# A change to a kernel

A Trainium2 kernel in raw Bass. Each change is traced through the code before it is run; then its result is given, and at the end why.

## The inputs

From the reference program:

~~~python
kernel_name = 'mk_dlrm_tower_d1_rec_r8_b570c2'
~~~

The reference program's inputs, by name, type and shape:

~~~text
dense_ctx: float32 [1024, 16]
ids: int32 [1024, 40]
tbl_0: float32 [125000, 16]
tbl_1: float32 [125000, 16]
tbl_2: float32 [1000, 16]
tbl_3: float32 [125000, 16]
tbl_4: float32 [1250, 16]
tbl_5: float32 [125000, 16]
tbl_6: float32 [125000, 16]
tbl_7: float32 [12500, 16]
tbl_8: float32 [1000, 16]
tbl_9: float32 [12500, 16]
tbl_10: float32 [12500, 16]
tbl_11: float32 [1000, 16]
tbl_12: float32 [125000, 16]
tbl_13: float32 [12500, 16]
tbl_14: float32 [125000, 16]
tbl_15: float32 [125000, 16]
tbl_16: float32 [125000, 16]
tbl_17: float32 [1250, 16]
tbl_18: float32 [1250, 16]
tbl_19: float32 [1000, 16]
tbl_20: float32 [125000, 16]
tbl_21: float32 [1250, 16]
tbl_22: float32 [1000, 16]
tbl_23: float32 [1250, 16]
tbl_24: float32 [1250, 16]
tbl_25: float32 [125000, 16]
tbl_26: float32 [12500, 16]
tbl_27: float32 [12500, 16]
tbl_28: float32 [1250, 16]
tbl_29: float32 [125000, 16]
tbl_30: float32 [125000, 16]
tbl_31: float32 [125000, 16]
tbl_32: float32 [1000, 16]
tbl_33: float32 [1250, 16]
tbl_34: float32 [12500, 16]
tbl_35: float32 [1000, 16]
tbl_36: float32 [1000, 16]
tbl_37: float32 [1000, 16]
tbl_38: float32 [1000, 16]
tbl_39: float32 [1000, 16]
W_top1: float32 [400, 512]
b_top1: float32 [512]
W_top2: float32 [512, 256]
b_top2: float32 [256]
W_top3: float32 [256, 1]
L0_rec_k0: float32 [128, 40, 40]
L0_rec_k1: float32 [128, 128, 40]
L0_rec_k2: float32 [128, 128, 40]
~~~

## The kernel

This version passes the check below. Parts that the changes do not touch are left out, as marked.

~~~python
from contextlib import ExitStack
import concourse.bass as bass
from concourse import mybir
F32 = mybir.dt.float32
F32R = mybir.dt.float32r
I32 = mybir.dt.int32
ALU = mybir.AluOpType
ACT = mybir.ActivationFunctionType
AX = mybir.AxisListType
P = 128
M, D = 40, 16
BATCH = 1024
QC = 512
QB = QC // D
QUADS = BATCH // QB
BB = P // D
JB = QC // P
BLOCKS = QUADS * JB
TB = P // BB
PARTIES = [*((first, 2 * TB) for first in range(0, BLOCKS - 2 * TB, 2 * TB)),
           (BLOCKS - 2 * TB, TB), (BLOCKS - TB, TB)]
ENDS = [first + size for first, size in PARTIES]
PARTY = max(size for first, size in PARTIES)
PARTY_OF_BLOCK = [i for i, (first, size) in enumerate(PARTIES) for k in range(size)]
MC = QC // P
CHUNKS = M // MC
M1 = M + 1
UNITS = [(0, 0, QC // 2), (0, QC // 2, QC // 2), *((n, 0, QC) for n in range(1, QUADS))]
UNIT_OF_BLOCK = [v for v, (n, at, cols) in enumerate(UNITS) for j in range(cols // P)]
UNIT_OF_QUAD = [1, *range(2, QUADS + 1)]
PACK = P // QB
EACH = M // PACK
HALF_PACK, HALF_EACH = 2 * PACK, EACH // 2
TURNS = 3
GP = TURNS * M
GROUPS = (M // 2 + 1) // TURNS
FIRST = GROUPS
ROWS = M + M // 2
HALF_ROWS = M + M // 2 + M // 10
PAIRS = ((0, 2), (2, 4), (4, 6), (6, 7))
HALF_PARTS = (0, 2, 4, 7)
NA = [5] * BLOCKS
NA[2:10:2] = [4] * 4
NA[BLOCKS - 2:] = [6, 7]
ND = [CHUNKS - n for n in NA]
YA, YD = 2, 3
RING = 8
A_LIST = [(b, a) for b in range(BLOCKS) for a in range(NA[b])]
V_LIST = [(b, c) for b in range(BLOCKS) for c in range(ND[b])]
A_AT = {chunk: i for i, chunk in enumerate(A_LIST)}
V_AT = {chunk: i for i, chunk in enumerate(V_LIST)}
SUMS_BEFORE = [sum(max(n - 1, 0) for n in NA[:b]) for b in range(BLOCKS + 1)]
AHEAD = [CHUNKS - n for n in ND]
# ... lines 54 to 56 left out
LATE_SUMS = 5
def slots():
    out, at = [], 0
    for b in range(BLOCKS):
        ahead = A_LIST[at:at + AHEAD[b]]
        at += len(ahead)
        size = max(ND[b] + len(ahead), CHUNKS)
        row, v = [], 0
        for u in range(size):
            if v < -(-(u + 1) * ND[b] // size):
                row.append(("V", b, v))
                v += 1
            elif ahead:
                row.append(("A", *ahead.pop(0)))
            else:
                row.append(None)
        assert v == ND[b] and not ahead
        out.append(row)
    assert at == len(A_LIST)
    return out
SLOTS = slots()
_times = [b + a / NA[b] for b, a in A_LIST] + [BLOCKS]
GATHERS_AT = [min((QUADS - 2) * EACH, 3 + int(_t * EACH / JB) + min(int(_t / 2), EACH - 3)) for _t in _times]
FRONT = {"first": (-24,), "pair": (-20, -13, -6, 2), "layer1": (1, 3, 5, 7, 8, 10, 11), "scalars": (17,),
         "ec": (17,), "x1_high": (12,), "x1_low": (13,), "z1": (14,)}
FRONT_OF_2 = {"first": (1,), "pair": (3, 6, 9, 11), "layer1": (9, 11, 13, 15, 17, 19, 20), "scalars": (4,),
              "ec": (5,), "x1_high": (21,), "x1_low": (22,), "z1": (23,)}
FRONT_OF_3 = {"first": (-8,), "pair": (-6, -2, 2, 6), "layer1": (1, 3, 5, 7, 8, 10, 11), "scalars": (-3,),
              "ec": (-3,), "x1_high": (12,), "x1_low": (13,), "z1": (14,)}
FRONT_OF_4 = {**FRONT, "first": (-17,), "pair": (-15, -11, -6, 2)}
FRONT_OF_HALF = {"first": ((0, 5),), "pair": ((0, 6), (0, 7), (0, 8), (0, 9)),
                 "layer1": ((0, 9), (0, 10), (0, 10), (0, 11), (0, 11), (1, 0), (1, 0)), "scalars": ((0, 8),),
                 "ec": ((0, 9),), "x1_high": ((1, 1),), "x1_low": ((1, 2),), "z1": ((1, 3),)}
FRONT_OF_1 = {"first": ((1, 8),), "pair": ((1, 9), (2, 0), (2, 1), (2, 3)),
              "layer1": ((2, 2), (2, 3), (2, 4), (2, 6), (2, 7), (2, 9), (2, 9)), "scalars": ((2, 0),),
              "ec": ((2, 1),), "x1_high": ((2, 10),), "x1_low": ((3, 0),), "z1": ((3, 2),)}
FRONTS = {2: FRONT_OF_2, 3: FRONT_OF_3, 4: FRONT_OF_4}
GB = 2
GRAMS = BLOCKS // GB
HALF = P // 2
HB = BB // 2
TURNED_AT = GB * HB * M1
MERGE_AT, MERGE_LATE_AT = 1, 4
GRAM_PLACES = [(GB * n + 3, 7) for n in range(GRAMS - 1)]
GRAM_PLACES[0:2] = (4, 6), (6, 9)
GRAM_AT = {at: n for n, at in enumerate(GRAM_PLACES)}
L3_FROM, L3_PARTS = 29, 14
Z_AFTER = L3_FROM + L3_PARTS
def chunks_after(b, u):
    ended = sum(end <= b for end in ENDS[:-1])
    return ended - 1, (b - ENDS[ended - 1] + 1) * CHUNKS + u if ended else -1
def place(name, i, v):
    if v <= 2:
        return (FRONT_OF_HALF, FRONT_OF_1)[v - 1][name][i]
    n = v - 1
    return divmod((n - 1) * JB * CHUNKS + FRONTS.get(n, FRONT)[name][i], CHUNKS)
STEPS_AT = {}
for _name in FRONT:
    for _v in range(1, len(UNITS)):
        for _i in range(len(FRONT[_name])):
            STEPS_AT.setdefault(place(_name, _i, _v), []).append((_name, _i, _v))
def grams_before(at):
    return sum(gram < at for gram in GRAM_PLACES)
def front_steps(b, u):
    return STEPS_AT.get((b, u), ())
def cin_tower(nc, e_rows, e_half, dense_t, ids, base, table, w1, b1, w2, b2, w3, k0_first, k0_second, k1_t, k2_t, out):
    B = BATCH
    H1, H2 = w1.shape[1], w2.shape[1]
    F1, F2 = H1 // P, H2 // P
    DC = dense_t.shape[0]
    with ExitStack() as ctx:
        def sb(name, shape, dt=F32):
            return ctx.enter_context(nc.sbuf_tensor(name, shape, dt))
        def shared(name, shape):
            with nc.sbuf_tensor(name, shape, F32) as tensor:
                pass
            return tensor, sb(name + "_late", shape, F32R)
        def sem(name):
            return ctx.enter_context(nc.semaphore(name))
# ... lines 136 to 139 left out
        rotated_odd, rotated_late = shared("rotated1", [P, GROUPS + 1, QC])
        rotated = [rotated_even, rotated_odd]
        k0s = sb("k0s", [GP, GROUPS, P])
        x1h = [sb(f"x1h{i}", [P, QC], F32R) for i in range(2)]
        x1l = [sb(f"x1l{i}", [P, QC], F32R) for i in range(2)]
        ec = [sb(f"ec{i}", [P, JB, M]) for i in range(4)]
# ... lines 146 to 154 left out
        x2 = [sb(f"x2{i}", [P, P]) for i in range(2 * GB)]
        mask = sb("mask", [P, BB])
        ebd = [sb(f"ebd{i}", [P, JB, BB, M1]) for i in range(2)]
        G = sb("G", [P, M1, PARTY * BB])
        k1_raw = G[:].rearrange("p m b -> p (m b)")[:, 0:M * P]
        ident = sb("ident", [P, P])
        z = [sb(f"z{i}", [P, B]) for i in range(3)]
        late = rotated[0][:].rearrange("p g c -> p (g c)")
        w1z = late[:, 0:3 * H1].rearrange("p (k n) -> p k n", k=3)
        w2s = late[:, 3 * H1:3 * H1 + F1 * H2].rearrange("p (k n) -> p k n", k=F1)
# ... lines 165 to 170 left out
        def mlp_operands(k1_part):
            sizes = (3 * H1, F1 * H2, F2, H1, B)
            ends = [sum(sizes[:n + 1]) for n in range(len(sizes))]
            rows = (P, P, P, DC, DC)
            return [k1_part[0:p, end - size:end] for p, size, end in zip(rows, sizes, ends)]
        operands = [w1z_flat, w2_flat, w3s[:], w1d, dense]
        operands_hi, operands_lo = mlp_operands(k1h), mlp_operands(k1l)
        def pieces(buffer):
            return [buffer[:, first:first + QC] for first in range(0, buffer.shape[1], QC)]
        free = [*pieces(rotated_late[:].rearrange("p g c -> p (g c)")), x1h[0][:], x1h[1][:], x1l[0][:], x1l[1][:],
                *pieces(scaled_late[:].rearrange("p r c -> p (r c)")), *pieces(k2_late[:])]
        z_hi, z_lo = ([free[6 * half + 3 * part:6 * half + 3 * part + 3] for half in range(2)] for part in range(2))
        h_hi, h_lo = ([free[12 + 6 * part:12 + 6 * part + F1], free[12 + 6 * part + F1:12 + 6 * part + F1 + F2]]
                      for part in range(2))
        G_flat = G[:].rearrange("p m b -> p (m b)")
        relu = [G_flat[:, (F1 + F2 + n) * QC:(F1 + F2 + n + 1) * QC] for n in range(3)]
        hidden = (F1, F2, 1)
        JOBS = [(half, layer, f) for half, layer in ((0, 0), (0, 1), (1, 0), (0, 2), (1, 1), (1, 2))
                for f in range(hidden[layer])]
        PARTS = [job for job in JOBS if job[1] < 2]
        y = partial[0:1, 0, :, :].rearrange("p k o -> p (k o)")
        def bank(name):
            return ctx.enter_context(nc.psum_tensor(name, [P, QC], F32))
        y_act = [bank(f"y_act{i}") for i in range(YA)]
        y_dve = [bank(f"y_dve{i}") for i in range(YD)]
        x1_ps, g_ps, f_ps = bank("x1_ps"), bank("g_ps"), bank("f_ps")
        k1_banks = [*y_act, *y_dve]
        mlp_banks = [*y_act, *y_dve, x1_ps, f_ps]
        ids_in, k0_in, k2_in, late_in = sem("ids_in"), sem("k0_in"), sem("k2_in"), sem("late_in")
        ids_first_in = sem("ids_first_in")
        k1_in = [sem(f"k1_in{part}") for part in range(CHUNKS // 2)]
        gathered = [sem(f"gathered{i}") for i in range(4)]
        stored = [sem(f"stored{i}") for i in range(3)]
        first_in = [sem(f"first_in{i}") for i in range(3)]
        groups_in = [sem(f"groups_in{i}") for i in range(2)]
        half_in = [sem(f"half_in{i}") for i in range(len(HALF_PARTS) - 1)]
        placed = [sem(f"placed{i}") for i in range(2)]
        out_done = sem("out_done")
        pool_const, ids_ready, sum_step = sem("pool_const"), sem("ids_ready"), sem("sum_step")
        scalars_turned, l1_step, ya_ready, yd_ready = (
            sem("scalars_turned"), sem("l1_step"), sem("ya_ready"), sem("yd_ready"))
        g_done, z3_done, mlp_done = sem("g_done"), sem("z3_done"), sem("mlp_done")
        k1h_ready, k1_copied, first_copied, ec_ready, x1h_ready = (
            sem("k1h_ready"), sem("k1_copied"), sem("first_copied"), sem("ec_ready"), sem("x1h_ready"))
        scaled_ready, g_out, z_out, mlp_out, split_high = (
            sem("scaled_ready"), sem("g_out"), sem("z_out"), sem("mlp_out"), sem("split_high"))
        k0_ready, k1l_ready, ebd_cleared, pair_ready = (
            sem("k0_ready"), sem("k1l_ready"), sem("ebd_cleared"), sem("pair_ready"))
        x1l_ready, z1_out, acc_step, x2_ready = sem("x1l_ready"), sem("z1_out"), sem("acc_step"), sem("x2_ready")
        split_low, h_high, h_low = sem("split_low"), sem("h_high"), sem("h_low")
        STORES, LOADS = 2, TURNS
        def lane(v, lanes):
            return lanes if v == 0 else UNITS[v][0] % lanes
        def gathered_count(v):
            n = UNITS[v][0]
            if v == 0:
                return 16 * HALF_EACH
            return 16 * (HALF_EACH if n % 3 == 0 else EACH) + 16 * EACH * (n // 3)
        def stored_count(v):
            return 16 * STORES * (1 if v == 0 else UNITS[v][0] // 2 + 1)
        def loaded_count(v):
            return 16 * LOADS * (1 if v == 0 else UNITS[v][0] // 2 + 1)
        def placed_count(n):
            return 16 * BB * (n // 2 + 1)
        def sums_count(b):
            return SUMS_BEFORE[b + 1]
        def used_count(i):
            b, a = A_LIST[i]
            return SUMS_BEFORE[b] + max(a, 1)
        def seeded_count(b):
            return MC * (V_AT[b, 0] + 1)
        def block_count(b):
            return MC * (V_AT[b, ND[b] - 1] + 1)
        LATE = 7 * 16
        K1_PARTS = CHUNKS // 2
        def e_rows_of(v):
            n, at, cols = UNITS[v]
            if v < 2:
                return e_half[v * HALF_ROWS:(v + 1) * HALF_ROWS, :]
            return e_rows[n * ROWS:(n + 1) * ROWS, :]
        def load_rows(engine, v, first_group, end_group, landed):
            n, at, cols = UNITS[v]
            for a in range(TURNS):
                dst = rotated[n % 2][a * M:(a + 1) * M, first_group:end_group, at:at + cols]
                rows = e_rows_of(v)
                row = 0 if first_group == FIRST else TURNS * first_group + a
                rows = rows[row:row + M, :]
                (down, _), (across, _) = rows.ap
                src = bass.AP(tensor=rows.tensor, offset=rows.offset,
                              ap=[[down, M], [TURNS * down, end_group - first_group], [across, cols]])
                engine.dma_start(dst, src).then_inc(landed, 16)
        block = ctx.enter_context(nc.Block())
        @block.sync
        def _(sp):
# ... lines 265 to 278 left out
            def load(v):
                n, at, cols = UNITS[v]
                sp.wait_ge(stored[lane(v, 2)], stored_count(v))
                if n >= 2:
                    sp.wait_ge(l1_step, GROUPS * (UNIT_OF_QUAD[n - 2] + 1))
                if v == 0:
                    for first, end, landed in zip(HALF_PARTS, HALF_PARTS[1:], half_in):
                        load_rows(sp, v, first, end, landed)
                else:
                    load_rows(sp, v, FIRST, FIRST + 1, first_in[lane(v, 2)])
                    load_rows(sp, v, 0, GROUPS, groups_in[lane(v, 2)])
            def place_diagonal(n):
                sp.wait_ge(ec_ready, UNIT_OF_QUAD[n] + 1)
                if n >= 2:
                    sp.wait_ge(g_done, JB // GB * (n - 1))
                for b in range(BB):
                    rows = slice(b * D, (b + 1) * D)
                    sp.dma_start(ebd[n % 2][rows, :, b, 0:M], ec[n % 4][rows, :, :]).then_inc(placed[n % 2], 16)
            ids_of = ids.rearrange("p (n g) -> p n g", g=EACH)
            sp.dma_start(ids_all[:, 0:1, :], ids_of[:, 0:1, :]).then_inc(ids_first_in, 16)
            sp.dma_start(base_sb[:], base.rearrange("p (k g) -> p k g", g=EACH)).then_inc(ids_first_in, 16)
            for part in range(K1_PARTS):
                cols = slice(part * 2 * QC, (part + 1) * 2 * QC)
                sp.dma_start(k1_raw[:, cols], k1_t[:, cols]).then_inc(k1_in[part], 16)
            sp.dma_start(k0s[:], k0_first).then_inc(k0_in, 16)
            sp.dma_start(k0b[:], k0_second).then_inc(k0_in, 16)
# ... lines 305 to 315 left out
            for n in range(QUADS):
# ... lines 317 to 321 left out
                if n == 1:
# ... lines 323 to 325 left out
                    sp.dma_start(b2s[:], b2).then_inc(late_in, 16)
            sp.wait_ge(l1_step, GROUPS * (len(UNITS) - 1))
            sp.dma_start(w1z, w1[0:3 * P, :].rearrange("(k p) n -> p k n", p=P)).then_inc(late_in, 16)
            sp.dma_start(w1d, w1[3 * P:3 * P + DC, :]).then_inc(late_in, 16)
# ... lines 330 to 334 left out
        SPLITS_OF_HALF = (len(operands_hi) + 3, len(operands_hi) + 6)
        @block.gpsimd
        def _(pool):
            def gather(n, g):
                if n >= 3 and g == 0:
                    pool.wait_ge(stored[(n - 3) % 2], stored_count(UNIT_OF_QUAD[n - 3]))
                pool.indirect_dma_start(e[n % 3][:, g * D:(g + 1) * D], None, table,
                                        bass.IndirectOffsetOnAxis(ap=ids_all[:, n, g:g + 1], axis=0))\
                    .then_inc(gathered[3 if n == 0 and g < HALF_EACH else n % 3], 16)
            nc.gpsimd.memset(mask[:], 1.0).then_inc(pool_const, 1)
            nc.gpsimd.memset(ident[:], 0.0).then_inc(pool_const, 1)
            pool.wait_ge(pool_const, 2)
            nc.gpsimd.affine_select(out=ident[:], in_=ident[:], compare_op=ALU.not_equal, fill=1.0, base=0,
                                    pattern=[[-1, P]], channel_multiplier=1).then_inc(pool_const, 1)
            nc.gpsimd.affine_select(out=mask[:], in_=mask[:], compare_op=ALU.is_ge, fill=0.0, base=0,
                                    pattern=[[-D, BB]], channel_multiplier=1).then_inc(pool_const, 1)
            pool.wait_ge(pool_const, 4)
            nc.gpsimd.affine_select(out=mask[:], in_=mask[:], compare_op=ALU.is_ge, fill=0.0, base=D - 1,
                                    pattern=[[D, BB]], channel_multiplier=-1).then_inc(pool_const, 1)
            pool.wait_ge(ids_first_in, 32)
            nc.gpsimd.tensor_tensor(ids_all[:, 0, :], ids_all[:, 0, :], base_sb[:, 0, :], ALU.add).then_inc(ids_ready, 1)
            pool.wait_ge(ids_ready, 1)
            for g in range(EACH):
                gather(0, g)
            pool.wait_ge(ids_in, 16)
            nc.gpsimd.tensor_tensor(ids_all[:, 1:QUADS, :], ids_all[:, 1:QUADS, :], base_sb[:, 1:2, :]
                                    .to_broadcast([P, QUADS - 1, EACH]), ALU.add).then_inc(ids_ready, 1)
            pool.wait_ge(ids_ready, 2)
            for g in range(EACH):
                gather(1, g)
            def add_chunk(i):
                b, a = A_LIST[i]
                pool.wait_ge(scaled_ready, i + 1)
                into = sums[:, b % 2, :]
                if a == 1:
                    if b >= 2 + LATE_SUMS:
                        pool.wait_ge(acc_step, seeded_count(b - 2))
                    elif b >= 2:
                        pool.wait_ge(x2_ready, b - 1)
                    first = scaled[:, (i - 1) % RING, :]
                else:
                    pool.wait_ge(sum_step, SUMS_BEFORE[b] + a - 1)
                    first = into
                nc.gpsimd.tensor_tensor(into, first, scaled[:, i % RING, :], ALU.add).then_inc(sum_step, 1)
            for i, (b, a) in enumerate(A_LIST):
                for q in range(GATHERS_AT[i - 1] if i else 0, GATHERS_AT[i]):
                    gather(2 + q // EACH, q % EACH)
                if a > 0:
                    add_chunk(i)
        @block.tensor
        def _(pe):
            def wait_g_ps(scalars_before, grams_before, parties_before):
                pe.wait_ge(ec_ready, scalars_before)
                if grams_before:
                    pe.wait_ge(g_out, grams_before)
                if parties_before:
                    pe.wait_ge(z_out, parties_before)
            def scalars(v):
                n, at, cols = UNITS[v]
                pe.wait_ge(first_in[lane(v, 2)], loaded_count(v))
                if v:
                    grams = grams_before(place("scalars", 0, v))
                    wait_g_ps(v, grams, sum(end < GB * grams for end in ENDS))
                for j in range(at // P, (at + cols) // P):
                    ins = nc.tensor.transpose(g_ps[:, TURNED_AT + j * M:TURNED_AT + (j + 1) * M], rotated[n % 2][0:M, FIRST, j * P:(j + 1) * P],
                                              ident[0:M, 0:M])
                ins.then_inc(scalars_turned, 1)
            def layer1(v, g):
                n, at, cols = UNITS[v]
                pe.wait_ge(pair_ready, len(PAIRS) * v + g // 2 + 1)
                if g == 0 and v:
                    pe.wait_ge(z1_out, v)
                    grams = grams_before(place("layer1", 0, v))
                    if grams:
                        pe.wait_ge(g_out, grams)
                nc.tensor.matmul(x1_ps[:, at:at + cols], k0s[:, g, :], rotated[n % 2][0:GP, g, at:at + cols],
                                 start=(g == 0), stop=(g == GROUPS - 1)).then_inc(l1_step, 1)
            def layer2(kind, b, c, met=set()):
                n, j, v = b // JB, b % JB, UNIT_OF_BLOCK[b]
                hi, lo = x1h[n % 2][:, j * P:(j + 1) * P], x1l[n % 2][:, j * P:(j + 1) * P]
                if v not in met:
                    met.add(v)
                    pe.wait_ge(x1h_ready, v + 1)
                    pe.wait_ge(x1l_ready, v + 1)
                if kind == "A":
                    i, u = A_AT[b, c], c
                    if i >= YA:
                        pe.wait_ge(scaled_ready, i - YA + 1)
                    dst, ready = y_act[i % YA], ya_ready
                else:
                    i, u = V_AT[b, c], NA[b] + c
                    if i >= YD:
                        pe.wait_ge(acc_step, MC * (i - YD + 1))
                    dst, ready = y_dve[i % YD], yd_ready
                cols = slice(u * QC, (u + 1) * QC)
                nc.tensor.matmul(dst[:], hi, k1h[:, cols], start=True, stop=False)
                nc.tensor.matmul(dst[:], hi, k1l[:, cols], start=False, stop=False)
                nc.tensor.matmul(dst[:], lo, k1h[:, cols], start=False, stop=True).then_inc(ready, 1)
            def gram(n):
                last = GB * n + GB - 1
                pe.wait_ge(x2_ready, last + 1)
                pe.wait_ge(placed[last // JB % 2], placed_count(last // JB))
                at = GRAM_PLACES[n] if n < len(GRAM_PLACES) else (BLOCKS, 0)
                wait_g_ps(1 + sum(at > place("scalars", 0, v) for v in range(1, len(UNITS))), n, PARTY_OF_BLOCK[GB * n])
                units = 1 + sum(at > place("layer1", GROUPS - 1, v) for v in range(1, len(UNITS)))
                assert units == 1 + sum(at > place("layer1", 0, v) for v in range(1, len(UNITS)))
                pe.wait_ge(z1_out, units)
                for i in range(GB):
                    b = GB * n + i
                    for half, bank in enumerate((g_ps, x1_ps)):
                        rows, samples = slice(half * HALF, (half + 1) * HALF), slice(half * HB, (half + 1) * HB)
                        ins = nc.tensor.matmul(bank[:, i * HB * M1:(i + 1) * HB * M1], x2[b % (2 * GB)][rows, :],
                                               ebd[b // JB % 2][rows, b % JB, samples, :].rearrange("p b m -> p (b m)"),
                                               start=True, stop=True)
                ins.then_inc(g_done, 1)
            def layer3(i, first_field, end_field):
                samples = PARTIES[i][1] * BB
                if first_field == 0:
                    pe.wait_ge(g_out, ENDS[i] // GB)
                    at = GRAM_PLACES[ENDS[i] // GB - 1] if ENDS[i] < BLOCKS else (BLOCKS, 0)
                    pe.wait_ge(ec_ready, 1 + sum(at >= place("scalars", 0, v) for v in range(1, len(UNITS))))
                    if i == 0:
                        pe.wait_ge(k2_in, 16)
                for m in range(first_field, end_field):
                    ins = nc.tensor.matmul(g_ps[:, 0:samples], k2[:, m * P:(m + 1) * P], G[:, m, 0:samples],
                                           start=(m == 0), stop=(m == M - 1))
                if end_field == M:
                    ins.then_inc(z3_done, 1)
            pe.wait_ge(pool_const, 5)
            scalars(0)
            pe.wait_ge(k0_ready, 1)
            for g in range(GROUPS):
                layer1(0, g)
            pe.wait_ge(k1l_ready, CHUNKS)
            for b in range(BLOCKS):
                for u, chunk in enumerate(SLOTS[b]):
                    if chunk is not None:
                        layer2(*chunk)
                    for name, i, v in front_steps(b, u):
                        if name == "scalars":
                            scalars(v)
                    if (b, u) in GRAM_AT:
                        gram(GRAM_AT[b, u])
                    party, passed = chunks_after(b, u)
                    if L3_FROM <= passed < L3_FROM + L3_PARTS:
                        layer3(party, *(M * (passed - L3_FROM + k) // L3_PARTS for k in range(2)))
                    for name, i, v in front_steps(b, u):
                        if name == "layer1":
                            layer1(v, i)
            gram(GRAMS - 1)
            layer3(len(PARTIES) - 1, 0, M)
            (w1h, w2h, w3h, w1dh, dense_h), (w1l, w2l, w3l, w1dl, dense_l) = operands_hi, operands_lo
            for done, (half, layer, f) in enumerate(JOBS):
                if done >= len(mlp_banks):
                    pe.wait_ge(mlp_out, done - len(mlp_banks) + 1)
                ps = mlp_banks[done % len(mlp_banks)][0:P if layer < 2 else 1, :]
                if layer == 0:
                    pe.wait_ge(split_low, SPLITS_OF_HALF[half])
                    cols = slice(half * QC, (half + 1) * QC)
                    factors = [(w1h[:, i * H1 + f * P:i * H1 + (f + 1) * P], w1l[:, i * H1 + f * P:i * H1 + (f + 1) * P],
                                z_hi[half][i], z_lo[half][i]) for i in range(3)]
                    factors.append((w1dh[:, f * P:(f + 1) * P], w1dl[:, f * P:(f + 1) * P],
                                    dense_h[:, cols], dense_l[:, cols]))
                else:
                    wh, wl, size = (w2h, w2l, H2) if layer == 1 else (w3h, w3l, 1)
                    width = min(P, size)
                    factors = [(wh[:, i * size + f * width:i * size + (f + 1) * width],
                                wl[:, i * size + f * width:i * size + (f + 1) * width],
                                h_hi[layer - 1][i], h_lo[layer - 1][i]) for i in range(hidden[layer - 1])]
                for i, (wh_i, wl_i, in_hi, in_lo) in enumerate(factors):
                    if layer and f == 0:
                        pe.wait_ge(h_low, PARTS.index((half, layer - 1, i)) + 1)
                    nc.tensor.matmul(ps, wh_i, in_hi, start=(i == 0), stop=False)
                    nc.tensor.matmul(ps, wl_i, in_hi, start=False, stop=False)
                    ins = nc.tensor.matmul(ps, wh_i, in_lo, start=False, stop=(i == len(factors) - 1))
                ins.then_inc(mlp_done, 1)
        @block.scalar
        def _(act):
            def copy_first(v):
                n, at, cols = UNITS[v]
                act.wait_ge(first_in[lane(v, 2)], loaded_count(v))
                if v:
                    act.wait_ge(pair_ready, len(PAIRS) * v)
                nc.scalar.copy(f_ps[0:GP, 0:cols], rotated[n % 2][0:GP, FIRST, at:at + cols]).then_inc(first_copied, 1)
            def take_scalars(v):
                n, at, cols = UNITS[v]
                act.wait_ge(scalars_turned, v + 1)
                if v and place("scalars", 0, v) in GRAM_AT:
                    act.wait_ge(g_done, GRAM_AT[place("scalars", 0, v)] + 1)
                if n >= 4:
                    act.wait_ge(acc_step, block_count(JB * (n - 3) - 1))
                    act.wait_ge(placed[n % 2], placed_count(n - 4))
                first, end = at // P, (at + cols) // P
                nc.scalar.copy(ec[n % 4][:, first:end, :], g_ps[:, TURNED_AT + first * M:TURNED_AT + end * M]
                               .rearrange("p (j m) -> p j m", m=M))\
                    .then_inc(ec_ready, 1)
            def take_x1(v):
                n, at, cols = UNITS[v]
                act.wait_ge(l1_step, GROUPS * (v + 1))
                nc.scalar.copy(x1h[n % 2][:, at:at + cols], x1_ps[:, at:at + cols]).then_inc(x1h_ready, 1)
            def scale_chunk(b, a):
                i, n, j = A_AT[b, a], b // JB, b % JB
                act.wait_ge(ya_ready, i + 1)
                if a == 0:
                    act.wait_ge(ec_ready, UNIT_OF_BLOCK[b] + 1)
                if i >= RING:
                    act.wait_ge(sum_step, used_count(i - RING))
                for k in range(MC):
                    m = a * MC + k
                    ins = nc.scalar.activation(scaled[:, i % RING, k * P:(k + 1) * P], y_act[i % YA][:, k * P:(k + 1) * P],
                                               ACT.Copy, scale=ec[n % 4][:, j, m:m + 1])
                ins.then_inc(scaled_ready, 1)
            def take_gram(n):
                act.wait_ge(g_done, n + 1)
                i = PARTY_OF_BLOCK[GB * n]
                first = (GB * n - PARTIES[i][0]) * BB
                if first == 0 and n:
                    act.wait_ge(z3_done, i)
                into = G[:, :, first:first + GB * BB].rearrange("p m (i h b) -> p h i b m", i=GB, h=2)
                for half, bank in enumerate((g_ps, x1_ps)):
                    ins = nc.scalar.copy(into[:, half], bank[:, 0:GB * HB * M1].rearrange("p (i b m) -> p i b m", i=GB, m=M1))
                ins.then_inc(g_out, 1)
            def take_z(i):
                first, size = PARTIES[i]
                samples = slice(first * BB, (first + size) * BB)
                act.wait_ge(g_out, ENDS[i] // GB)
                nc.scalar.copy(z[1][:, samples], G[:, M, 0:size * BB])
                act.wait_ge(z3_done, i + 1)
                nc.scalar.copy(z[2][:, samples], g_ps[:, 0:size * BB]).then_inc(z_out, 1)
            for part in range(CHUNKS):
                cols = slice(part * QC, (part + 1) * QC)
                act.wait_ge(k1_in[part * K1_PARTS // CHUNKS], 16)
                nc.scalar.copy(k1h[:, cols], k1_raw[:, cols]).then_inc(k1h_ready, 1)
                if part >= len(k1_banks):
                    act.wait_ge(k1l_ready, part - len(k1_banks) + 1)
                nc.scalar.copy(k1_banks[part % len(k1_banks)][:], k1_raw[:, cols]).then_inc(k1_copied, 1)
                if part == CHUNKS - 1:
                    act.wait_ge(stored[lane(0, 2)], stored_count(0))
                    load_rows(act, 0, FIRST, FIRST + 1, first_in[lane(0, 2)])
            copy_first(0)
            take_scalars(0)
            take_x1(0)
            for b in range(BLOCKS):
                for u, chunk in enumerate(SLOTS[b]):
                    if chunk is not None and chunk[0] == "A":
                        scale_chunk(*chunk[1:])
                    if (b, u) in GRAM_AT:
                        take_gram(GRAM_AT[b, u])
                    party, passed = chunks_after(b, u)
                    if passed == Z_AFTER:
                        take_z(party)
                    for name, i, v in front_steps(b, u):
                        if name == "first":
                            copy_first(v)
                        elif name == "ec":
                            take_scalars(v)
                        elif name == "x1_high":
                            take_x1(v)
            take_gram(GRAMS - 1)
            act.wait_ge(late_in, LATE)
            for source, hi in zip(operands, operands_hi):
                nc.scalar.copy(hi, source).then_inc(split_high, 1)
            act.wait_ge(z1_out, len(UNITS))
            for half in range(2):
                if half == 1:
                    take_z(len(PARTIES) - 1)
                    act.wait_ge(z_out, len(PARTIES))
                for i in range(3):
                    nc.scalar.copy(z_hi[half][i], z[i][:, half * QC:(half + 1) * QC]).then_inc(split_high, 1)
            for done, (half, layer, f) in enumerate(JOBS):
                act.wait_ge(mlp_done, done + 1)
                ps = mlp_banks[done % len(mlp_banks)]
                if layer == 2:
                    nc.scalar.copy(y[:, half * QC:(half + 1) * QC], ps[0:1, :]).then_inc(mlp_out, 1)
                    continue
                part = PARTS.index((half, layer, f))
                if part >= len(relu):
                    act.wait_ge(h_low, part - len(relu) + 1)
                bias = (b1s, b2s)[layer][:, f:f + 1]
                nc.scalar.activation(relu[part % len(relu)], ps[:], ACT.Relu, bias=bias).then_inc(mlp_out, 1)
        @block.vector
        def _(dve):
            def pair(v, i):
                n, at, cols = UNITS[v]
                first, end = PAIRS[i]
                if i == 0:
                    dve.wait_ge(first_copied, v + 1)
# ... lines 622 to 624 left out
                elif i == 0:
                    dve.wait_ge(groups_in[lane(v, 2)], loaded_count(v))
                rows = rotated[n % 2][0:GP, first:end, at:at + cols]
                own = f_ps[0:GP, 0:cols].rearrange("p (a c) -> p a c", a=1).to_broadcast([GP, end - first, cols])
                nc.vector.tensor_tensor(rows, own, rows, ALU.mult).then_inc(pair_ready, 1)
            def take_x1(v):
                n, at, cols = UNITS[v]
                dve.wait_ge(x1h_ready, v + 1)
                nc.vector.tensor_tensor(x1l[n % 2][:, at:at + cols], x1_ps[:, at:at + cols],
                                        x1h[n % 2][:, at:at + cols].bitcast(F32), ALU.subtract).then_inc(x1l_ready, 1)
            def take_z1(v):
                n, at, cols = UNITS[v]
                nc.vector.tensor_reduce(z[0][:, (n * QC + at) // D:(n * QC + at + cols) // D],
                                        x1_ps[:, at:at + cols].rearrange("p (b d) -> p b d", d=D),
                                        AX.X, ALU.add).then_inc(z1_out, 1)
            def sum_chunk(b, c):
                i, n, j = V_AT[b, c], b // JB, b % JB
                dve.wait_ge(yd_ready, i + 1)
                if c == 0:
                    dve.wait_ge(ec_ready, UNIT_OF_BLOCK[b] + 1)
                    if b >= LATE_SUMS:
                        dve.wait_ge(sum_step, sums_count(b))
# ... lines 647 to 661 left out
            def merge(b):
                dve.wait_ge(acc_step, block_count(b))
                if b >= 2 * GB:
                    dve.wait_ge(g_done, (b - 2 * GB) // GB + 1)
                if b < LATE_SUMS:
                    dve.wait_ge(sum_step, sums_count(b))
                terms = partial[:, b % 2, 0:2 * MC if b < LATE_SUMS else MC, :]
                nc.vector.tensor_reduce(x2[b % (2 * GB)][:], terms.rearrange("p k o -> p o k"), AX.X, ALU.add)\
                    .then_inc(x2_ready, 1)
# ... lines 671 to 677 left out
            for part in range(CHUNKS):
                cols = slice(part * QC, (part + 1) * QC)
                dve.wait_ge(k1h_ready, part + 1)
                dve.wait_ge(k1_copied, part + 1)
                nc.vector.tensor_tensor(k1l[:, cols], k1_banks[part % len(k1_banks)][:], k1h[:, cols].bitcast(F32),
                                        ALU.subtract).then_inc(k1l_ready, 1)
# ... lines 684 to 703 left out
            merge(BLOCKS - 1)
            dve.wait_ge(g_done, GRAMS)
            lows = list(zip(operands, operands_hi, operands_lo)) + [
                (z[i][:, half * QC:(half + 1) * QC], z_hi[half][i], z_lo[half][i]) for half in range(2) for i in range(3)]
# ... lines 708 to 710 left out
            for part, (half, layer, f) in enumerate(PARTS):
                dve.wait_ge(mlp_out, JOBS.index((half, layer, f)) + 1)
                full, hi = relu[part % len(relu)], h_hi[layer][f]
                if half:
                    dve.wait_ge(mlp_done, JOBS.index((0, layer + 1, hidden[layer + 1] - 1)) + 1)
                nc.vector.tensor_copy(hi, full).then_inc(h_high, 1)
                dve.wait_ge(h_high, part + 1)
                nc.vector.tensor_tensor(h_lo[layer][f], full, hi.bitcast(F32), ALU.subtract).then_inc(h_low, 1)
def kernel(**inputs):
# ... lines 720 to 737 left out
    first, second = [], []
# ... lines 739 to 755 left out
    ap = {k: nc.dram_tensor("in_" + k, v.shape, mybir.dt.from_np(v.dtype), kind="ExternalInput").ap()
          for k, v in arrays.items()}
    B = a["ids"].shape[0]
    out = nc.dram_tensor("out_y", (1, B), F32, kind="ExternalOutput").ap()
    e_rows = nc.dram_tensor("e_rows", (QUADS * ROWS, QC), F32, kind="Internal").ap()
    e_half = nc.dram_tensor("e_half", (2 * HALF_ROWS, QC // 2), F32, kind="Internal").ap()
# ... lines 762 to 766 left out
~~~

## The check

Each version is built for the chip and then run in the instruction-level simulator with its race detector on. The run must end, and the outputs must be finite and agree with the reference within bounds. A version can fail by a data race, a semaphore race, a deadlock, NaN or inf, wrong values, a read of memory that it has not written, or a refusal by the build. The simulator fills memory that was never written with NaN and refuses most reads of bytes that still belong to an earlier tile. The race detector takes semaphore waits and drains, with what follows from them, as order. Queue order serves between TensorE's matmuls and transposes, except in the row-tile case below; on another engine it does not order a compute instruction's write after an earlier compute instruction's read, whatever the distance. It also counts as data races, when nothing orders them, two engines on one PSUM bank and 32-partition quadrant, reads included; two matmuls from different row tiles of one tiling mode into one bank and quadrant; and two Pool instructions in which different Q7 cores both read or both write the same 16 partitions, the cores being counted from each operand's start partition. A wait on an engine's compute instruction covers its earlier compute instructions. Most reads of SBUF or PSUM bytes last written under another tensor's name are refused, padding included.

## Change 1, to the kernel above

~~~diff
--- before.py
+++ after.py
@@ -77,7 +77,7 @@
 SLOTS = slots()
 _times = [b + a / NA[b] for b, a in A_LIST] + [BLOCKS]
 GATHERS_AT = [min((QUADS - 2) * EACH, 3 + int(_t * EACH / JB) + min(int(_t / 2), EACH - 3)) for _t in _times]
-FRONT = {"first": (-24,), "pair": (-20, -13, -6, 2), "layer1": (1, 3, 5, 7, 8, 10, 11), "scalars": (17,),
+FRONT = {"first": (-22,), "pair": (-19, -13, -6, 2), "layer1": (1, 3, 5, 7, 8, 10, 11), "scalars": (17,),
          "ec": (17,), "x1_high": (12,), "x1_low": (13,), "z1": (14,)}
 FRONT_OF_2 = {"first": (1,), "pair": (3, 6, 9, 11), "layer1": (9, 11, 13, 15, 17, 19, 20), "scalars": (4,),
               "ec": (5,), "x1_high": (21,), "x1_low": (22,), "z1": (23,)}
@@ -91,16 +91,21 @@
               "layer1": ((2, 2), (2, 3), (2, 4), (2, 6), (2, 7), (2, 9), (2, 9)), "scalars": ((2, 0),),
               "ec": ((2, 1),), "x1_high": ((2, 10),), "x1_low": ((3, 0),), "z1": ((3, 2),)}
 FRONTS = {2: FRONT_OF_2, 3: FRONT_OF_3, 4: FRONT_OF_4}
-GB = 2
+GB = JB
 GRAMS = BLOCKS // GB
 HALF = P // 2
 HB = BB // 2
-TURNED_AT = GB * HB * M1
+GRAM_STEPS = [(0, 3, "f", 0), (1, 0, "x1", 0), (0, 0, "g", 0), (1, 1, "x1", 1), (0, 1, "g", 1), (1, 2, "x1", 2),
+              (0, 2, "g", 2), (1, 3, "f", 1)]
+TURNED_AT = 2 * HB * M1
+TURNED_IN_G = 4
 MERGE_AT, MERGE_LATE_AT = 1, 4
-GRAM_PLACES = [(GB * n + 3, 7) for n in range(GRAMS - 1)]
-GRAM_PLACES[0:2] = (4, 6), (6, 9)
+GRAM_PLACES = [(GB * (n + 1) + 1, 7) for n in range(GRAMS - 1)]
+GRAM_PLACES[0] = (GB + 2, 5)
 GRAM_AT = {at: n for n, at in enumerate(GRAM_PLACES)}
-L3_FROM, L3_PARTS = 29, 14
+GRAM_TAKEN_AT = {divmod(b * CHUNKS + u + later, CHUNKS): (n, part)
+                 for n, (b, u) in enumerate(GRAM_PLACES) for part, later in enumerate((0, 2, 4))}
+L3_FROM, L3_PARTS = 34, 14
 Z_AFTER = L3_FROM + L3_PARTS
 def chunks_after(b, u):
     ended = sum(end <= b for end in ENDS[:-1])
@@ -195,6 +200,10 @@
         y_dve = [bank(f"y_dve{i}") for i in range(YD)]
         x1_ps, g_ps, f_ps = bank("x1_ps"), bank("g_ps"), bank("f_ps")
         k1_banks = [*y_act, *y_dve]
+        gram_banks = {"g": g_ps, "x1": x1_ps, "f": f_ps}
+        def turned_of(v):
+            bank = g_ps if UNITS[v][0] < TURNED_IN_G else f_ps
+            return bank[:, TURNED_AT:TURNED_AT + JB * M]
         mlp_banks = [*y_act, *y_dve, x1_ps, f_ps]
         ids_in, k0_in, k2_in, late_in = sem("ids_in"), sem("k0_in"), sem("k2_in"), sem("late_in")
         ids_first_in = sem("ids_first_in")
@@ -210,6 +219,7 @@
         scalars_turned, l1_step, ya_ready, yd_ready = (
             sem("scalars_turned"), sem("l1_step"), sem("ya_ready"), sem("yd_ready"))
         g_done, z3_done, mlp_done = sem("g_done"), sem("z3_done"), sem("mlp_done")
+        f_lower_done = sem("f_lower_done")
         k1h_ready, k1_copied, first_copied, ec_ready, x1h_ready = (
             sem("k1h_ready"), sem("k1_copied"), sem("first_copied"), sem("ec_ready"), sem("x1h_ready"))
         scaled_ready, g_out, z_out, mlp_out, split_high = (
@@ -383,20 +393,20 @@
                     add_chunk(i)
         @block.tensor
         def _(pe):
-            def wait_g_ps(scalars_before, grams_before, parties_before):
-                pe.wait_ge(ec_ready, scalars_before)
-                if grams_before:
-                    pe.wait_ge(g_out, grams_before)
-                if parties_before:
-                    pe.wait_ge(z_out, parties_before)
+            def wait_turned(v, at):
+                pe.wait_ge(ec_ready, v)
+                grams = grams_before(at)
+                if grams:
+                    pe.wait_ge(g_out, grams)
+                if UNITS[v][0] >= TURNED_IN_G:
+                    pe.wait_ge(pair_ready, len(PAIRS) * (v + 1))
             def scalars(v):
                 n, at, cols = UNITS[v]
                 pe.wait_ge(first_in[lane(v, 2)], loaded_count(v))
                 if v:
-                    grams = grams_before(place("scalars", 0, v))
-                    wait_g_ps(v, grams, sum(end < GB * grams for end in ENDS))
+                    wait_turned(v, place("scalars", 0, v))
                 for j in range(at // P, (at + cols) // P):
-                    ins = nc.tensor.transpose(g_ps[:, TURNED_AT + j * M:TURNED_AT + (j + 1) * M], rotated[n % 2][0:M, FIRST, j * P:(j + 1) * P],
+                    ins = nc.tensor.transpose(turned_of(v)[:, j * M:(j + 1) * M], rotated[n % 2][0:M, FIRST, j * P:(j + 1) * P],
                                               ident[0:M, 0:M])
                 ins.then_inc(scalars_turned, 1)
             def layer1(v, g):
@@ -435,24 +445,33 @@
                 pe.wait_ge(x2_ready, last + 1)
                 pe.wait_ge(placed[last // JB % 2], placed_count(last // JB))
                 at = GRAM_PLACES[n] if n < len(GRAM_PLACES) else (BLOCKS, 0)
-                wait_g_ps(1 + sum(at > place("scalars", 0, v) for v in range(1, len(UNITS))), n, PARTY_OF_BLOCK[GB * n])
+                pe.wait_ge(ec_ready, 1 + sum(at > place("scalars", 0, v) for v in range(1, len(UNITS))
+                                             if UNITS[v][0] < TURNED_IN_G))
+                if n:
+                    pe.wait_ge(g_out, n)
+                if PARTY_OF_BLOCK[GB * n]:
+                    pe.wait_ge(z_out, PARTY_OF_BLOCK[GB * n])
                 units = 1 + sum(at > place("layer1", GROUPS - 1, v) for v in range(1, len(UNITS)))
                 assert units == 1 + sum(at > place("layer1", 0, v) for v in range(1, len(UNITS)))
                 pe.wait_ge(z1_out, units)
-                for i in range(GB):
-                    b = GB * n + i
-                    for half, bank in enumerate((g_ps, x1_ps)):
-                        rows, samples = slice(half * HALF, (half + 1) * HALF), slice(half * HB, (half + 1) * HB)
-                        ins = nc.tensor.matmul(bank[:, i * HB * M1:(i + 1) * HB * M1], x2[b % (2 * GB)][rows, :],
-                                               ebd[b // JB % 2][rows, b % JB, samples, :].rearrange("p b m -> p (b m)"),
-                                               start=True, stop=True)
+                units = 1 + sum(at > place("pair", len(PAIRS) - 1, v) for v in range(1, len(UNITS)))
+                assert units == 1 + sum(at > place("first", 0, v) for v in range(1, len(UNITS)))
+                pe.wait_ge(pair_ready, len(PAIRS) * units)
+                for half, j, name, k in GRAM_STEPS:
+                    b = GB * n + j
+                    if (name, half) == ("f", 1):
+                        pe.wait_ge(f_lower_done, n + 1)
+                    rows, samples = slice(half * HALF, (half + 1) * HALF), slice(half * HB, (half + 1) * HB)
+                    ins = nc.tensor.matmul(gram_banks[name][:, k * HB * M1:(k + 1) * HB * M1], x2[b % (2 * GB)][rows, :],
+                                           ebd[b // JB % 2][rows, b % JB, samples, :].rearrange("p b m -> p (b m)"),
+                                           start=True, stop=True)
+                    if (name, half) == ("f", 0):
+                        ins.then_inc(f_lower_done, 1)
                 ins.then_inc(g_done, 1)
             def layer3(i, first_field, end_field):
                 samples = PARTIES[i][1] * BB
                 if first_field == 0:
                     pe.wait_ge(g_out, ENDS[i] // GB)
-                    at = GRAM_PLACES[ENDS[i] // GB - 1] if ENDS[i] < BLOCKS else (BLOCKS, 0)
-                    pe.wait_ge(ec_ready, 1 + sum(at >= place("scalars", 0, v) for v in range(1, len(UNITS))))
                     if i == 0:
                         pe.wait_ge(k2_in, 16)
                 for m in range(first_field, end_field):
@@ -525,7 +544,7 @@
                     act.wait_ge(acc_step, block_count(JB * (n - 3) - 1))
                     act.wait_ge(placed[n % 2], placed_count(n - 4))
                 first, end = at // P, (at + cols) // P
-                nc.scalar.copy(ec[n % 4][:, first:end, :], g_ps[:, TURNED_AT + first * M:TURNED_AT + end * M]
+                nc.scalar.copy(ec[n % 4][:, first:end, :], turned_of(v)[:, first * M:end * M]
                                .rearrange("p (j m) -> p j m", m=M))\
                     .then_inc(ec_ready, 1)
             def take_x1(v):
@@ -544,16 +563,21 @@
                     ins = nc.scalar.activation(scaled[:, i % RING, k * P:(k + 1) * P], y_act[i % YA][:, k * P:(k + 1) * P],
                                                ACT.Copy, scale=ec[n % 4][:, j, m:m + 1])
                 ins.then_inc(scaled_ready, 1)
-            def take_gram(n):
+            def take_gram(n, part):
                 act.wait_ge(g_done, n + 1)
                 i = PARTY_OF_BLOCK[GB * n]
                 first = (GB * n - PARTIES[i][0]) * BB
-                if first == 0 and n:
+                if first == 0 and n and part == 0:
                     act.wait_ge(z3_done, i)
                 into = G[:, :, first:first + GB * BB].rearrange("p m (i h b) -> p h i b m", i=GB, h=2)
-                for half, bank in enumerate((g_ps, x1_ps)):
-                    ins = nc.scalar.copy(into[:, half], bank[:, 0:GB * HB * M1].rearrange("p (i b m) -> p i b m", i=GB, m=M1))
-                ins.then_inc(g_out, 1)
+                if part == 0:
+                    nc.scalar.copy(into[:, :, GB - 1], f_ps[:, 0:2 * HB * M1].rearrange("p (h b m) -> p h b m", h=2, m=M1))
+                    return
+                half, bank = ((1, x1_ps), (0, g_ps))[part - 1]
+                ins = nc.scalar.copy(into[:, half, 0:GB - 1], bank[:, 0:(GB - 1) * HB * M1]
+                                     .rearrange("p (i b m) -> p i b m", i=GB - 1, m=M1))
+                if part == 2:
+                    ins.then_inc(g_out, 1)
             def take_z(i):
                 first, size = PARTIES[i]
                 samples = slice(first * BB, (first + size) * BB)
@@ -578,8 +602,8 @@
                 for u, chunk in enumerate(SLOTS[b]):
                     if chunk is not None and chunk[0] == "A":
                         scale_chunk(*chunk[1:])
-                    if (b, u) in GRAM_AT:
-                        take_gram(GRAM_AT[b, u])
+                    if (b, u) in GRAM_TAKEN_AT:
+                        take_gram(*GRAM_TAKEN_AT[b, u])
                     party, passed = chunks_after(b, u)
                     if passed == Z_AFTER:
                         take_z(party)
@@ -590,7 +614,8 @@
                             take_scalars(v)
                         elif name == "x1_high":
                             take_x1(v)
-            take_gram(GRAMS - 1)
+            for part in range(3):
+                take_gram(GRAMS - 1, part)
             act.wait_ge(late_in, LATE)
             for source, hi in zip(operands, operands_hi):
                 nc.scalar.copy(hi, source).then_inc(split_high, 1)
~~~

### Trace

1. Hunks in order.
 - `FRONT`: steady "first" moves from -24 to -22, and the first "pair" from -20 to -19.
 - `GB = JB` = 4, so GRAMS = 32. `GRAM_STEPS`, `TURNED_AT`, `TURNED_IN_G`, `GRAM_PLACES`, `GRAM_TAKEN_AT` and `L3_FROM` are new or changed. `x2` grows to 8 tensors.
 - `gram_banks` and `turned_of` choose among g_ps, x1_ps and f_ps. `f_lower_done` is a new semaphore.
 - PE: `wait_turned` replaces `wait_g_ps`. `gram` issues 8 matmuls. `layer3` loses an ec_ready wait.
 - ACT: `take_scalars` reads `turned_of(v)`. `take_gram` has three parts.

2. Shapes. BB = 8, HB = 4, M1 = 41, so one gram piece is 164 columns. g_ps and x1_ps hold k = 0..2, that is 492 of 512 columns. f_ps holds k = 0, 1 (columns 0:328), then turned scalars at 328:488. All fit one bank. Piece k = 2 of g_ps (328:492) overlaps the turned scalars of quads 0 to 3, and `gram` waits ec_ready for exactly those units. The x2 growth is 4 * 512 = 2 KiB per partition; no total can be formed, because allocations are partly left out.

3. Are the eight matmuls legal across row tiles? g_ps gets only half 0 and x1_ps only half 1. f_ps gets half 0 first and half 1 last, with `pe.wait_ge(f_lower_done, n + 1)` between them. That wait also covers the transposes of `scalars(v)` issued earlier into f_ps from partitions 0:40. The next gram waits `g_out` n. The row-tile suspicion ends there.

4. Places as flat slots 10*b + u. Gram 0 is at 65, gram 1 at 97, gram 2 at 137, then every 40 (gram 30 at 1257); gram 31 comes after the loop. `scalars` and `ec` of quad 4 are at 3*40+17 = 137, of quad 5 at 177. "first" of quad 3 is at 72, of quad 4 at 103, of quad 5 at 4*40-22 = 138. The pairs of quad 4 are at 105, 109, 114, 122. Both `assert` lines hold: at 97, quad 3 is whole (72 to 86) and quad 4 has not begun; at 137, quad 4 is whole and quad 5 has not begun.

5. Does x2 or ebd reuse break? merge(b) waits g_done (b-8)//4+1, the gram that read x2[b%8]. `place_diagonal(n)` waits g_done n-1, which covers gram n-2, the last reader of ebd[n%2]. Gram n waits x2_ready 4n+4 and placed_count(n). These counts fit the new GB. The merge call sites are left out (kernel, vector loop).

6. Layer 3: party 0 ends at 32. Gram 7 is at (33,7) and its parts are taken at (33,7), (33,9), (34,1). passed = 34 means (34,4), and `layer3` waits g_out 8. Its last part is at (35,7) and take_z at (35,8). Gram 8 at (37,7) waits z_out 1. Scalars of quads 4 and up no longer touch g_ps, so the removed ec_ready wait is replaced by the bank change together with the earlier gram waits. No cycle shows here.

7. PE writes to f_ps. `scalars(v)` at 137 (v = 5) waits ec_ready 5, g_out 2 and pair_ready 24, so the DVE reads of f_ps by quad 4's pairs are over. `take_scalars` waits g_done when its place is in GRAM_AT, so ACT does not read f_ps while gram 2 writes the bank.

8. ACT's own accesses to f_ps. Before the change ACT only wrote f_ps, in `copy_first`. Now ACT also reads it twice: `nc.scalar.copy(into[:, :, GB - 1], f_ps[:, 0:2 * HB * M1]...)` in part 0, and `take_scalars` through `turned_of(v)` for quads 4 and up. Does anything order a later `copy_first` write after those reads? The check does not let ScalarE's queue order a write after an earlier read.

9. First trip. Gram 0's part 0 is at 65 and the next copy_first at 72. Block 6 has NA = 4, with A slots at u = 2, 4, 7, 9, so ACT runs scale chunks at 67, 69 and 71 (block 7, u = 1). The chunk at 71 waits ya_ready, and its PE matmul waited `scaled_ready, i - YA + 1`, the count of the chunk at 67. That chunk follows part 0, so the read is covered.

10. Second trip. Part 0 is at 97 and copy_first of quad 4 at 103. Blocks 9 and 10 have NA = 5 with A chunks on odd slots: 99, 101, 103. The chunk at 103 runs before the front steps of its slot and depends on the chunk at 99. Covered again.

11. Steady trip. At 137, (13,7), ACT runs its A chunk, then `take_gram(2, 0)` reading f_ps 0:328, then `take_scalars(5)` reading f_ps 328:488. At 138, (13,8), block 13 has a V chunk (NA = 5, even slot), so ACT's next instruction is `copy_first(6)`, writing f_ps[0:120, 0:512]. Both reads overlap that write.

12. Which waits stand between? `copy_first(6)` has `act.wait_ge(first_in[lane(v, 2)], loaded_count(v))` and `act.wait_ge(pair_ready, len(PAIRS) * v)` with 24.
 - The 24th pair is quad 4's at slot 122. It cannot depend on an ACT read at 137; PE itself required it before the transposes.
 - The load of quad 5 waits for stored rows and for `l1_step` of quad 3, whose layer1 ended at slot 91.
 - Part 0 has no increment of its own. Its first covering increment is `ec_ready` of take_scalars(5), and ACT waits for nothing that follows from ec_ready 6 before the write.
 - The waits inside take_scalars(5) (scalars_turned, g_done, acc_step, placed) come before its own read. None follows from part 0 either, since ACT has incremented nothing after it.

13. Can an unseen line supply the edge? The needed wait would sit on ACT between take_scalars and copy_first, and the ACT block is printed whole. Unseen DVE and SP lines could matter only through pair_ready 24 or first_in, and PE's printed wait on pair_ready 24 precedes the transposes that these reads need. A load of quad 5 made to wait for ec_ready 6 would be the only other route; the printed `load` waits do not have it. The old code treats ACT's own accesses to `z` differently: before the copies into `z_hi[1]` read what `take_z` wrote, ACT performs `act.wait_ge(z_out, len(PARTIES))` on its own counter.

14. Remaining places. Parts 1 and 2 at slots +2 and +4 read x1_ps and g_ps, which ACT never writes; PE's layer1 and scalars wait g_out. G writes for a new party are ordered through g_done, since gram waited z_out. After the last gram the three parts run in order with no later copy_first. No deadlock, bounds fault or uninitialized read shows.

15. Weighing. The write after read on f_ps at slot 137 to 138 is in the fixed ACT program and repeats every 40 slots in the steady state, on every schedule. The first two grams escape only by distance in A chunks. The forecast is a data race on f_ps between ACT's reads in `take_gram(2, 0)` / `take_scalars(5)` and the write in `copy_first(6)`.

Verdict before the run: it fails with a data race (chance of passing: 10 in 100).

### Result

The version failed with a data race.

~~~text
RaceCondition: Single-core race (core 0)
WRITE(f_ps) without proper synchronization with prior op READ(f_ps) which is Activation instruction #335, but this WRITE is only synchronized with Activation instructions through #326.
Prior Instruction I-10677 : ACT TensorCopy wait:S[g_done]>=3 out=[dt.float32@G_set+88:[[10496, 128], [1, 8], [256, 41]]] in=[dt.float32@f_ps_set:[[512, 128], [1, 328]]] 
Current Instruction I-10685 : ACT TensorCopy wait:S[pair_ready]>=24 out=[dt.float32@f_ps_set:[[512, 120], [1, 512]]] in=[dt.float32@rotated1_set+3584:[[4096, 120], [1, 512]]]  update:S[first_copied]++1
~~~

## Trying a fix

Steps 11 and 12 found this fault. Activation instruction #335, the f_ps read of columns 0:328 behind g_done 3, is `take_gram(2, 0)`; the write is `copy_first(6)`, whose pair_ready 24 covers ACT only through #326. A self-wait on `ec_ready` supplies the order, also for the turned scalars' read.

~~~diff
--- before.py
+++ after.py
@@ -535,4 +535,5 @@
                 if v:
                     act.wait_ge(pair_ready, len(PAIRS) * v)
+                    act.wait_ge(ec_ready, v)
                 nc.scalar.copy(f_ps[0:GP, 0:cols], rotated[n % 2][0:GP, FIRST, at:at + cols]).then_inc(first_copied, 1)
             def take_scalars(v):
~~~

`take_scalars(v - 1)` precedes `copy_first(v)` in ACT's program for every v, so count v is always reachable and adds no cycle. In the steady state it follows part 0 in the same slot, so both f_ps reads are covered. The first two grams still rest on their scale chunks, which the run passed before this message. The remaining risk is a later fault, at the first layer 3 or the tail, that this one hid. Chance of passing: 85 in 100.

The patched version passed the check.

The run confirms the edge; no chip ran it. The patch cures the fault; the added wait is unneeded for v up to 5. "whose pair_ready 24 covers ACT only through #326" misattributes that number: quad 4's last pair sits at slot 122, and #326 likely ends slot 133's chunk, reached through `ya_ready`. Part 0 still has no increment of its own: the first two reads rely on chunk spacing.

## Why change 1 failed

The check's rule decides: on ACT, queue order does not order a write after an earlier read. Before the change ACT read the scalars and grams from `g_ps` and `x1_ps`, which it never wrote. Harm on a chip is unclear: the Trainium skill's VectorE page measures stale same-engine reads after writes, its ScalarE page says back-to-back ACTIVATEs overlap. The measured case is a read after a write, and the case here is a write after a read.

The trace in hindsight. The forecast was right. Steps 11 and 12 decided it, with the very pair in the message.

Step 8 is too sure in "ACT only wrote f_ps, in `copy_first`": `mlp_banks` already held `f_ps` seventh, and `JOBS` has 14 entries (`W_top1` is [400, 512] and `W_top2` [512, 256]), so the sentence is false, because ACT's loop over `JOBS` reads it too. Nothing depends on that slip.

Steps 9 and 10 recount correctly: the chunks at 71 and 103 cover those at 67 and 99, after the reads at 65 and 97. The message settles that no unseen line orders the read in part 0 before the write. Step 5 left the `merge` call sites open, and step 2 the space total; the patched version, with the same layout, met neither as a fault.

To carry over. When a change makes an engine other than TensorE read memory that it also writes, check that each later write over the bytes read comes after a wait on an increment that follows from that read, or after an explicit drain of that engine; a wait that protects another engine's reads of the same memory may be met before it.
